# Deepening the layer-norm pipeline of the MLP phase by one unit, with a double-buffered centred activation and a rescheduled MLP loop

A Trainium2 kernel in raw Bass, reviewed for correctness before it was run.

## The reference

~~~python
import numpy as np
import jax
import jax.numpy as jnp
def _softmax(x, axis=-1):
    return jax.nn.softmax(x, axis=axis)
def _gelu(x):
    return jax.nn.gelu(x, approximate=True)
def _silu(x):
    return jax.nn.silu(x)
def _sigmoid(x):
    return jax.nn.sigmoid(x)
def _layernorm(x, axis=-1, eps=1e-05):
    m = jnp.mean(x, axis=axis, keepdims=True)
    v = jnp.var(x, axis=axis, keepdims=True)
    return (x - m) / jnp.sqrt(v + eps)
def _scatter_add(tgt, idx, src, axis=0):
    return tgt.at[idx].add(src)
def _segment_sum(src, seg, n):
    return jax.ops.segment_sum(src, seg, n)
kernel_name = 'mk_conv_seq_d1_conv_nhwc192_r4_ff4c45'
def setup_inputs(seed: int=0):
    np.random.seed(seed)
    _w = jnp.asarray
    def _rec_inputs():
        import jax
        import jax.numpy as jnp
        _gk = jax.random.key(seed)
        x = -0.0001476 + 0.9999 * jax.random.normal(jax.random.fold_in(_gk, 1), (16, 56, 56, 48), jnp.float32)
        return x
    x = _rec_inputs()
    def _L0_conv_setup():
        import jax, jax.numpy as jnp
        import numpy as np
        B = 16
        H = 56
        W = 56
        C = 48
        WS = 7
        SS = 3
        NH = 6
        N = WS * WS
        HD = C // NH
        HID = 4 * C
        NW = H // WS * (W // WS)
        SCALE = HD ** (-0.5)
        EPS = 1e-05
        def _rel_pos_index():
            coords = np.stack(np.meshgrid(np.arange(WS), np.arange(WS), indexing='ij'))
            cf = coords.reshape(2, -1)
            rel = (cf[:, :, None] - cf[:, None, :]).transpose(1, 2, 0)
            rel[:, :, 0] += WS - 1
            rel[:, :, 1] += WS - 1
            rel[:, :, 0] *= 2 * WS - 1
            return jnp.asarray(rel.sum(-1))
        def _attn_mask():
            img = np.zeros((H, W))
            cnt = 0
            for hs in (slice(0, -WS), slice(-WS, -SS), slice(-SS, None)):
                for ws in (slice(0, -WS), slice(-WS, -SS), slice(-SS, None)):
                    img[hs, ws] = cnt
                    cnt += 1
            mw = img.reshape(H // WS, WS, W // WS, WS).transpose(0, 2, 1, 3).reshape(-1, N)
            am = mw[:, None, :] - mw[:, :, None]
            return jnp.asarray(np.where(am != 0, -100.0, 0.0).astype(np.float32))
        RPI = _rel_pos_index()
        MASK = _attn_mask()
        def _ln(x, g, b):
            m = jnp.mean(x, -1, keepdims=True)
            v = jnp.mean(jnp.square(x - m), -1, keepdims=True)
            return (x - m) / jnp.sqrt(v + EPS) * g + b
        key = jax.random.key(seed)
        ks = jax.random.split(key, 16)
        f = jax.random.normal
        return {'x': f(ks[0], (B, H, W, C), jnp.float32), 'norm1_g': jnp.ones((C,), jnp.float32), 'norm1_b': jnp.zeros((C,), jnp.float32), 'qkv_w': f(ks[1], (C, 3 * C), jnp.float32) * 0.02, 'qkv_b': jnp.zeros((3 * C,), jnp.float32), 'rpb_table': f(ks[2], ((2 * WS - 1) * (2 * WS - 1), NH), jnp.float32) * 0.02, 'proj_w': f(ks[3], (C, C), jnp.float32) * 0.02, 'proj_b': jnp.zeros((C,), jnp.float32), 'norm2_g': jnp.ones((C,), jnp.float32), 'norm2_b': jnp.zeros((C,), jnp.float32), 'fc1_w': f(ks[4], (C, HID), jnp.float32) * 0.02, 'fc1_b': jnp.zeros((HID,), jnp.float32), 'fc2_w': f(ks[5], (HID, C), jnp.float32) * 0.02, 'fc2_b': jnp.zeros((C,), jnp.float32)}
    _L0_conv_all = _L0_conv_setup()
    _L0_conv_in = {k: v for k, v in _L0_conv_all.items() if k in ('norm1_g', 'norm1_b', 'qkv_w', 'qkv_b', 'rpb_table', 'proj_w', 'proj_b', 'norm2_g', 'norm2_b', 'fc1_w', 'fc1_b', 'fc2_w', 'fc2_b')}
    del _L0_conv_all
    return {'x': x, 'L0_conv_norm1_g': _L0_conv_in['norm1_g'], 'L0_conv_norm1_b': _L0_conv_in['norm1_b'], 'L0_conv_qkv_w': _L0_conv_in['qkv_w'], 'L0_conv_qkv_b': _L0_conv_in['qkv_b'], 'L0_conv_rpb_table': _L0_conv_in['rpb_table'], 'L0_conv_proj_w': _L0_conv_in['proj_w'], 'L0_conv_proj_b': _L0_conv_in['proj_b'], 'L0_conv_norm2_g': _L0_conv_in['norm2_g'], 'L0_conv_norm2_b': _L0_conv_in['norm2_b'], 'L0_conv_fc1_w': _L0_conv_in['fc1_w'], 'L0_conv_fc1_b': _L0_conv_in['fc1_b'], 'L0_conv_fc2_w': _L0_conv_in['fc2_w'], 'L0_conv_fc2_b': _L0_conv_in['fc2_b']}
def reference(x, L0_conv_norm1_g, L0_conv_norm1_b, L0_conv_qkv_w, L0_conv_qkv_b, L0_conv_rpb_table, L0_conv_proj_w, L0_conv_proj_b, L0_conv_norm2_g, L0_conv_norm2_b, L0_conv_fc1_w, L0_conv_fc1_b, L0_conv_fc2_w, L0_conv_fc2_b):
    import jax
    import jax.numpy as jnp
    def _L0_conv_ref(x, norm1_g, norm1_b, qkv_w, qkv_b, rpb_table, proj_w, proj_b, norm2_g, norm2_b, fc1_w, fc1_b, fc2_w, fc2_b):
        import jax, jax.numpy as jnp
        import numpy as np
        B = 16
        H = 56
        W = 56
        C = 48
        WS = 7
        SS = 3
        NH = 6
        N = WS * WS
        HD = C // NH
        HID = 4 * C
        NW = H // WS * (W // WS)
        SCALE = HD ** (-0.5)
        EPS = 1e-05
        def _rel_pos_index():
            coords = np.stack(np.meshgrid(np.arange(WS), np.arange(WS), indexing='ij'))
            cf = coords.reshape(2, -1)
            rel = (cf[:, :, None] - cf[:, None, :]).transpose(1, 2, 0)
            rel[:, :, 0] += WS - 1
            rel[:, :, 1] += WS - 1
            rel[:, :, 0] *= 2 * WS - 1
            return jnp.asarray(rel.sum(-1))
        def _attn_mask():
            img = np.zeros((H, W))
            cnt = 0
            for hs in (slice(0, -WS), slice(-WS, -SS), slice(-SS, None)):
                for ws in (slice(0, -WS), slice(-WS, -SS), slice(-SS, None)):
                    img[hs, ws] = cnt
                    cnt += 1
            mw = img.reshape(H // WS, WS, W // WS, WS).transpose(0, 2, 1, 3).reshape(-1, N)
            am = mw[:, None, :] - mw[:, :, None]
            return jnp.asarray(np.where(am != 0, -100.0, 0.0).astype(np.float32))
        RPI = _rel_pos_index()
        MASK = _attn_mask()
        def _ln(x, g, b):
            m = jnp.mean(x, -1, keepdims=True)
            v = jnp.mean(jnp.square(x - m), -1, keepdims=True)
            return (x - m) / jnp.sqrt(v + EPS) * g + b
        shortcut = x
        xn = _ln(x, norm1_g, norm1_b)
        xs = jnp.roll(xn, (-SS, -SS), axis=(1, 2))
        xw = xs.reshape(B, H // WS, WS, W // WS, WS, C).transpose(0, 1, 3, 2, 4, 5).reshape(-1, N, C)
        qkv = (xw @ qkv_w + qkv_b).reshape(-1, N, 3, NH, HD).transpose(2, 0, 3, 1, 4)
        q, k, v = (qkv[0], qkv[1], qkv[2])
        attn = jnp.einsum('bhnd,bhmd->bhnm', q * SCALE, k)
        rpb = rpb_table[RPI.reshape(-1)].reshape(N, N, NH).transpose(2, 0, 1)
        attn = attn + rpb[None]
        attn = attn.reshape(B, NW, NH, N, N) + MASK[None, :, None]
        attn = jax.nn.softmax(attn.reshape(-1, NH, N, N), axis=-1)
        out = jnp.einsum('bhnm,bhmd->bnhd', attn, v).reshape(-1, N, C)
        out = out @ proj_w + proj_b
        out = out.reshape(B, H // WS, W // WS, WS, WS, C).transpose(0, 1, 3, 2, 4, 5).reshape(B, H, W, C)
        out = jnp.roll(out, (SS, SS), axis=(1, 2))
        x1 = shortcut + out
        h = _ln(x1, norm2_g, norm2_b)
        h = jax.nn.gelu(h @ fc1_w + fc1_b, approximate=False)
        h = h @ fc2_w + fc2_b
        return x1 + h
    def _gn(v, G=32, eps=1e-05):
        B_, H_, W_, C_ = v.shape
        g = v.reshape(B_, H_, W_, G, C_ // G)
        m = jnp.mean(g, axis=(1, 2, 4), keepdims=True)
        s = jnp.var(g, axis=(1, 2, 4), keepdims=True)
        return ((g - m) / jnp.sqrt(s + eps)).reshape(v.shape)
    def _ln_c(v, eps=1e-06):
        m = jnp.mean(v, axis=-1, keepdims=True)
        s = jnp.var(v, axis=-1, keepdims=True)
        return (v - m) / jnp.sqrt(s + eps)
    def _ln_t(v, eps=1e-05):
        m = jnp.mean(v, axis=-1, keepdims=True)
        s = jnp.var(v, axis=-1, keepdims=True)
        return (v - m) / jnp.sqrt(s + eps)
    def _to_tokens(v):
        B_, H_, W_, C_ = v.shape
        return v.reshape(B_, H_ * W_, C_)
    def _from_tokens(t, like):
        return t.reshape(like.shape)
    x = _L0_conv_ref(x, L0_conv_norm1_g, L0_conv_norm1_b, L0_conv_qkv_w, L0_conv_qkv_b, L0_conv_rpb_table, L0_conv_proj_w, L0_conv_proj_b, L0_conv_norm2_g, L0_conv_norm2_b, L0_conv_fc1_w, L0_conv_fc1_b, L0_conv_fc2_w, L0_conv_fc2_b)
    return x
_drawn_inputs = setup_inputs
def setup_inputs(seed=0):
    import zlib
    import numpy as np
    out = dict(_drawn_inputs(seed))
    spreads = {'L0_conv_norm1_g': (1.0, 0.6),
     'L0_conv_norm1_b': (0.0, 0.8),
     'L0_conv_qkv_b': (0.0, 0.707),
     'L0_conv_proj_b': (0.0, 0.1),
     'L0_conv_norm2_g': (1.0, 0.6),
     'L0_conv_norm2_b': (0.0, 0.8),
     'L0_conv_fc1_b': (0.0, 0.447),
     'L0_conv_fc2_b': (0.0, 0.1)}
    factors = {'L0_conv_qkv_w': 8.0,
     'L0_conv_rpb_table': 8.0,
     'L0_conv_proj_w': 4.682,
     'L0_conv_fc1_w': 2.778}
    for name, (base, spread) in spreads.items():
        noise = np.random.default_rng([zlib.crc32(name.encode()), seed]).standard_normal(out[name].shape)
        drawn = base * np.exp(spread * noise) if base else spread * noise
        out[name] = jnp.asarray(drawn.astype(out[name].dtype))
    for name, factor in factors.items():
        out[name] = (out[name] * factor).astype(out[name].dtype)
    return out
~~~

## The kernel before

This version passed the check below.

Parts that the change does not touch are left out, as marked.

~~~python
import numpy as np
import concourse.bass as bass
from concourse import mybir
from contextlib import ExitStack
B, H, W, C = 16, 56, 56, 48
WS, SS, NH = 7, 3, 6
N = WS * WS
HD = C // NH
HID = 4 * C
NWX = W // WS
EPS = 1e-5
UW = 16
UNITS = B * (H // WS) * NWX // UW
EDGE = UNITS - UNITS // (H // WS)
TOK = UW * N
CH = 7
PT = TOK // CH
HALF = TOK // 2
PAIRS = UW // 2
G, HP = 2, 3
GP = 64
AP_ = GP + N
FULL = 128
KQ = 32
KD = HP * HD
MROW = KQ + KD
HL = 2 * C + 1
COLS = HP * N
CP = HD + 1
SX, SWT = 4096.0, 64.0
SQ = 16.0
SB = SQ * SQ
SM = 4096.0
SV = 64.0
SO = 256.0
LOGP = 8 * float(np.log(2.0))
WQ = 0
WK = FULL
WV = 2 * FULL
WF1 = WV + C
WF1B = WF1 + FULL
WP = WF1B + 2 * FULL
WCOLS = WP + C
HTOK = 4 * PT
TLAG = 3
PLAG = 5
GW = HTOK + FULL - PT
def exists(u):
    return not isinstance(u, int) or 0 <= u < UNITS
def done(u):
    return min(max(u + 1, 0), UNITS) if isinstance(u, int) else u + 1
def wait(engine, semaphore, value):
    if not (isinstance(value, int) and value <= 0):
        engine.wait_ge(semaphore, value)
def t_pair(t, slot):
    return (t - 1, slot - TLAG) if slot >= TLAG else (t - 2, slot - TLAG + PAIRS)
def v_pair(t, slot):
    return (t - 1, slot - PLAG) if slot >= PLAG else (t - 2, slot - PLAG + PAIRS)
def lin_at(t, k):
    if not isinstance(t, int):
        return 6 * t + 1 + k
    return (4 * done(t) + (min(k, 4) if exists(t + 1) else 0) + done(t - 4) + (1 if k > 4 and exists(t - 3) else 0)
            + done(t - 1) + (1 if k > 5 and exists(t) else 0))
def swin_block_kernel(nc, x, weights, gains, shifts, w2, b2, rpb, headrow_d, grow_d, maskt, ident, onescol, out):
    f32, f16 = mybir.dt.float32, mybir.dt.float16
    ALU, ACT, AX = mybir.AluOpType, mybir.ActivationFunctionType, mybir.AxisListType
    ctx = ExitStack()
    with ctx:
        def sb(name, shape, dt, within=ctx):
            return within.enter_context(nc.sbuf_tensor(name, shape, dt))
        def sem(name):
            return ctx.enter_context(nc.semaphore(name))
        xres = sb("xres", [PT, UNITS, CH * C], f32)
        nmean = sb("nmean", [PT, CH], f32)
        xc = sb("xc", [PT, CH, C], f32)
        sq = sb("sq", [PT, CH, C], f32)
        ssum = sb("ssum", [PT, CH], f32)
        var = sb("var", [PT, CH], f32)
        rstd = sb("rstd", [PT, CH], f32)
        mhalf = sb("mhalf", [PT, CH], f32)
        xn = sb("xn", [PT, CH, C], f32)
        xtok = sb("xtok", [PT, CH, FULL], f16)
        wh = sb("wh", [HL, WCOLS], f16)
        wl = sb("wl", [HL, WCOLS], f16)
        w2h = sb("w2h", [128, 3, C], f16)
        w2l = sb("w2l", [128, 3, C], f16)
        b2t = sb("b2t", [PT, C], f32)
        idt = sb("idt", [FULL, FULL], f16)
        banks = [ctx.enter_context(nc.psum_tensor(f"bank{i}", [128, 512], f32)) for i in range(7)]
        psT = ctx.enter_context(nc.psum_tensor("psT", [128, 1024], f16))
        lin, sc, st, po = banks[0], banks[1:3], banks[3:5], banks[5:7]
        s_x = [sem(f"x_loaded{i}") for i in range(2)]
        s_const = sem("constants_loaded")
        s_prep = sem("weights_prepared")
        s_prep_p = sem("shift_products")
        s_link = sem("preparation_chain")
        s_sum = sem("sums_ready")
        s_mean = sem("mean_ready")
        s_xc = sem("centred")
        s_sq = sem("squared")
        s_var = sem("variance_ready")
        s_pow = sem("rstd_ready")
        s_xn = sem("normalized")
        s_xhi = sem("x_high_ready")
        s_xlo = sem("x_low_ready")
        s_xtp = sem("x_transposed")
        s_xT = sem("xT_ready")
        s_lin = sem("lin_full")
        s_linfree = sem("lin_free")
        s_high = sem("qk_high_ready")
        s_vhigh = sem("v_high_ready")
        s_sb = sem("score_operands_ready")
        s_tb = sem("tscore_operands_ready")
        s_qbh = sem("q_low_blocks_ready")
        s_s = sem("scores_full")
        s_max = sem("rowmax_ready")
        s_m16 = sem("m16_ready")
        s_mtp = sem("m_transposed")
        s_mT = sem("mT_ready")
        s_mrow = sem("m_rows_written")
        s_st = sem("tscores_full")
        s_exp = sem("probs_ready")
        s_pl = sem("probs_low_ready")
        s_pv = sem("pv_done")
        s_rsum = sem("rsum_ready")
        s_norm = sem("attention_normalized")
        s_ohi = sem("o_high_ready")
        s_olo = sem("o_low_ready")
        s_otp = sem("o_transposed")
        s_OT = sem("OT_ready")
        s_pads = sem("mlp_pads_ready")
        s_h = sem("hidden_full")
        s_g = sem("gelu_ready")
        s_gl = sem("gelu_low_ready")
        s_x1b = sem("x1_with_bias")
        s_y = sem("y_full")
        s_yo = sem("y_ready")
        s_store = [sem(f"stored{i}") for i in range(2)]
        NCONST = 16 * 14
        def x_of(u):
            return xres[:, bass.ds(u, 1), :].rearrange("p u (c n) -> p (u c) n", n=C)
        def ln_sum(dve, u):
            nc.vector.tensor_reduce(ssum[:, :], x_of(u), AX.X, ALU.add).then_inc(s_sum, 1)
        def ln_mean(dve, n):
            dve.wait_ge(s_sum, 2 * n - 1)
            nc.vector.tensor_scalar(nmean[:, :], ssum[:, :], -1.0 / C, None, ALU.mult).then_inc(s_mean, 1)
        def ln_centre(pool, u, n):
            pool.wait_ge(s_mean, n)
            nc.gpsimd.tensor_tensor(xc[:, :, :], x_of(u), nmean[:, :].unsqueeze(2).to_broadcast([PT, CH, C]),
                                    ALU.add).then_inc(s_xc, 1)
        def ln_square(act, n):
            act.wait_ge(s_xc, n)
            nc.scalar.activation(sq[:, :, :], xc[:, :, :], ACT.Square).then_inc(s_sq, 1)
        def ln_sum_squares(dve, n):
            dve.wait_ge(s_sq, n)
            nc.vector.tensor_reduce(ssum[:, :], sq[:, :, :], AX.X, ALU.add).then_inc(s_sum, 1)
        def ln_variance(dve, n):
            dve.wait_ge(s_sum, 2 * n)
            nc.vector.tensor_scalar(var[:, :], ssum[:, :], 1.0 / C, EPS, ALU.mult, ALU.add).then_inc(s_var, 1)
        def ln_rsqrt(pool, n):
            pool.wait_ge(s_var, n)
            nc.gpsimd.tensor_tensor(rstd[:, :], var[:, :], mhalf[:, :], ALU.pow).then_inc(s_pow, 1)
        def ln_scale(pool, n):
            pool.wait_ge(s_pow, n + 1)
            nc.gpsimd.tensor_tensor(xn[:, :, :], xc[:, :, :], rstd[:, :].unsqueeze(2).to_broadcast([PT, CH, C]),
                                    ALU.mult).then_inc(s_xn, 1)
        def ln_high(act, n):
            act.wait_ge(s_xn, n)
            wait(act, s_xtp, n - 1)
            nc.scalar.activation(xtok[:, :, 0:C], xn[:, :, :], ACT.Copy, scale=SX).then_inc(s_xhi, 1)
        def ln_low(dve, n):
            dve.wait_ge(s_xhi, n)
            nc.vector.scalar_tensor_tensor(xtok[:, :, C:2 * C], xn[:, :, :], SX, xtok[:, :, 0:C],
                                           ALU.mult, ALU.subtract).then_inc(s_xlo, 1)
        def x_transposes(pe, n):
            pe.wait_ge(s_xlo, n)
            for c in range(CH):
                i = nc.tensor.transpose(psT[:, c * PT:(c + 1) * PT], xtok[:, c, :], idt[0:PT, 0:PT])
            i.then_inc(s_xtp, 1)
        actx = ExitStack()
        ctx.enter_context(actx)
        def sba(name, shape, dt):
            return sb(name, shape, dt, actx)
        w32 = sba("w32", [HL, WCOLS], f32)
        gain = sba("gain", [2 * C, 2], f32)
        shift = sba("shift", [C, 2, HL], f32)
        w2f = sba("w2f", [128, 3, C], f32)
        rpb32 = sba("rpb32", [AP_, 2, COLS], f32)
        mask32 = sba("mask32", [AP_, 4, COLS], f32)
        bs_h = sba("bs_h", [AP_, 4, COLS], f16)
        bt_h = sba("bt_h", [AP_, 4, COLS], f16)
        bt_l = sba("bt_l", [AP_, 4, COLS], f16)
        headrow = sba("headrow", [FULL, HP], f32)
        grow = sba("grow", [FULL, G], f32)
        xT = [sba(f"xT{i}", [HL, UW, GP], f16) for i in range(2)]
        QA = [sba(f"QA{i}", [FULL, UW, N], f16) for i in range(2)]
        KA = [sba(f"KA{i}", [FULL, UW, N], f16) for i in range(2)]
        QB = [sba(f"QB{i}", [FULL, UW, N], f16) for i in range(2)]
        QAg = [sba(f"QAg{i}", [FULL, UW, G, GP], f16) for i in range(2)]
        KAh = [sba(f"KAh{i}", [FULL, HP, UW, N], f16) for i in range(2)]
        KAg = [sba(f"KAg{i}", [FULL, UW, G, GP], f16) for i in range(2)]
        QAh = [sba(f"QAh{i}", [FULL, HP, UW, N], f16) for i in range(2)]
        QBh = [sba(f"QBh{i}", [FULL, HP, UW, N], f16) for i in range(2)]
        Vh = [sba(f"Vh{i}", [AP_, 2, PAIRS, HP, G * CP], f16) for i in range(2)]
        Vl = [sba(f"Vl{i}", [AP_, 2, PAIRS, HP, G * CP], f16) for i in range(2)]
        rowmax = sba("rowmax", [AP_, UW, HP], f32)
        m16 = sba("m16", [AP_, FULL], f16)
        mT = sba("mT", [HP * UW, AP_], f16)
# ... lines 209 to 214 left out
        OT = sba("OT", [HL, TOK + FULL - PT], f16)
# ... lines 216 to 219 left out
        def attention_phase(e, step):
            for t in range(-2, TLAG):
                step(t, t % 2, False)
            with e.Fori(3, EDGE - 2, 2) as i:
                step(i, 1, False)
                step(i + 1, 0, False)
            for t in range(EDGE - 1, EDGE + 2):
                step(t, t % 2, False)
            with e.Fori(EDGE + 2, UNITS - 3, 2) as i:
                step(i, 0, True)
                step(i + 1, 1, True)
            for t in range(UNITS - 2, UNITS + 3):
                step(t, t % 2, True)
        def wrapped(u, late):
            return u >= EDGE if isinstance(u, int) else late
        block = actx.enter_context(nc.Block())
        @block.sync
        def _(sp):
            for dst, src in ((w32, weights), (gain, gains), (shift, shifts), (w2f, w2), (b2t, b2), (rpb32, rpb),
                             (mask32, maskt), (idt, ident), (headrow, headrow_d), (grow, grow_d), (Vh[0], onescol[0]),
                             (Vh[1], onescol[0]), (Vl[0], onescol[1]), (Vl[1], onescol[1])):
                sp.dma_start(dst[:], src).then_inc(s_const, 16)
            def load(u, par):
                wait(sp, s_x[par], 8 * (u - par))
                sp.dma_start(xres[:, bass.ds(u, 1), :], x[bass.ds(u, 1), :, :].rearrange("u p n -> p u n")).then_inc(s_x[par], 16)
            for u in range(3):
                load(u, u % 2)
            def step(t, par, late):
                if exists(t + 5) and not late:
                    load(t + 5, 1 - par)
                if isinstance(t, int) and t == EDGE + 1:
                    load(t + 6, par)
                if exists(t - 1):
                    sp.wait_ge(s_mT, done(t - 1))
                    sp.wait_ge(s_qbh, done(t - 1))
                    for g in range(G):
                        sp.dma_start(QBh[1 - par][MROW + g:MROW + g + 1, :, :, :].rearrange("o a w n -> o (a w) n"),
                                     mT[:, g * GP:g * GP + N]).then_inc(s_mrow, 16)
            attention_phase(sp, step)
        @block.gpsimd
        def _(pool):
            nc.gpsimd.memset(mhalf[:, :], -0.5).then_inc(s_pow, 1)
            pool.wait_ge(s_pow, 1)
            pool.wait_ge(s_prep, 1)
            def step(t, par, late):
                def low(u, p):
                    pool.wait_ge(s_exp, PAIRS * u + p + 1)
                    nc.gpsimd.tensor_tensor(pl[p % 4][:, :, :, 0:N].rearrange("p a w n -> p w a n"), p32[p % 4][:, :, :, :],
                                            ph[p % 4][:, :, :, 0:N].rearrange("p a w n -> p w a n"),
                                            ALU.subtract).then_inc(s_pl, 1)
                for s in range(PAIRS):
                    u, p = t_pair(t, s)
                    if exists(u):
                        low(u, p)
                    if exists(t + 2):
                        if s == 1:
                            ln_centre(pool, t + 2, t + 3)
                        if s == 3:
                            ln_rsqrt(pool, t + 3)
                        if s == 4:
                            ln_scale(pool, t + 3)
                    if exists(t) and s >= 5:
                        hp = s - 5
                        dst, src = QBh[par][:, hp, :, :], QB[par]
                        lo = 0
                        if hp == 0:
                            pool.wait_ge(s_linfree, lin_at(t, 0))
                            nc.gpsimd.tensor_tensor(dst[:, 0, :], src[:, 0, :], headrow[:, 0:1].to_broadcast([FULL, N]),
                                                    ALU.mult)
                            lo = 1
                        i = nc.gpsimd.tensor_scalar(dst[:, lo:UW, :].rearrange("p w n -> p (w n)"),
                                                    src[:, lo:UW, :].rearrange("p w n -> p (w n)"),
                                                    headrow[:, hp:hp + 1], 1.0, ALU.mult, ALU.mult)
                        if hp == HP - 1:
                            i.then_inc(s_qbh, 1)
            attention_phase(pool, step)
        @block.scalar
        def _(act):
            act.wait_ge(s_prep, 1)
            def step(t, par, late):
                def qk_high(j):
                    dst = (KA, QA)[j // 2][1 - par][:, 8 * (j % 2):8 * (j % 2) + 8, :].rearrange("p w n -> p (w n)")
                    act.wait_ge(s_lin, lin_at(t, j) + 1)
                    if j == 0:
                        wait(act, s_tb, 4 * done(t - 1))
                    nc.scalar.activation(dst, lin[:, 0:HALF], ACT.Copy, scale=SQ / (SX * SWT)).then_inc(s_high, 1)
                def v_high():
                    act.wait_ge(s_lin, lin_at(t, 5) + 1)
                    wait(act, s_pv, PAIRS * done(t - 2))
                    for w in range(2):
                        for g in range(G):
                            i = nc.scalar.activation(v_dst(Vh, par, w, g), v_src(w, g), ACT.Copy, scale=SV / (SX * SWT))
                    i.then_inc(s_vhigh, 1)
                def exp(u, p):
                    act.wait_ge(s_st, PAIRS * u + p + 1)
                    wait(act, s_pv, PAIRS * u + p - 3)
                    src = st[p % 2][0:AP_, 0:2 * COLS].rearrange("p (w a n) -> p w a n", w=2, n=N)
                    nc.scalar.activation(ph[p % 4][:, :, :, 0:N].rearrange("p a w n -> p w a n"), src, ACT.Exp,
                                         scale=1.0 / SB)
                    nc.scalar.activation(p32[p % 4][:, :, :, :], src, ACT.Exp, scale=1.0 / SB).then_inc(s_exp, 1)
                for s in range(PAIRS):
                    if exists(t + 1) and 1 <= s < 5:
                        qk_high(s - 1)
                    if exists(t) and s == 6:
                        v_high()
                    u, p = t_pair(t, s)
                    if exists(u):
                        exp(u, p)
                    if exists(t - 3) and s == 1:
                        act.wait_ge(s_otp, done(t - 3))
                        nc.scalar.activation(OT[:, 0:TOK].rearrange("p (w n) -> p w n", n=N),
                                             psT[0:HL, :].rearrange("p (w n) -> p w n", n=GP)[:, :, 0:N],
                                             ACT.Copy).then_inc(s_OT, 1)
                    if exists(t + 2) and s == 2:
                        ln_square(act, t + 3)
                    if exists(t) and s in (3, 4):
                        if s == 3:
                            wait(act, s_st, PAIRS * done(t - 2))
                        nc.scalar.activation(QAh[par][:, s - 2, :, :], QA[par][:, :, :], ACT.Copy,
                                             scale=headrow[:, s - 2:s - 1]).then_inc(s_tb, 1)
                    if exists(t + 2) and s == 6:
                        ln_high(act, t + 3)
                    if exists(t - 2) and s == 6:
                        act.wait_ge(s_norm, 2 * done(t - 2))
                        nc.scalar.activation(otok[:, :, 0:C], on[:, :, :], ACT.Copy).then_inc(s_ohi, 1)
                    if exists(t + 2) and s == 7:
                        act.wait_ge(s_xtp, done(t + 2))
                        nc.scalar.activation(xT[par][:, :, 0:N], psT[0:HL, 0:TOK].rearrange("p (w n) -> p w n", n=N),
                                             ACT.Copy).then_inc(s_xT, 1)
            attention_phase(act, step)
        @block.tensor
        def _(pe):
            pe.wait_ge(s_const, NCONST)
            nc.tensor.matmul(banks[0][0:HL, 0:WF1], shift[:, 0, :], w32[0:C, 0:WF1], start=True, stop=True).then_inc(s_prep_p, 1)
            nc.tensor.matmul(banks[1][0:HL, 0:WP - WF1], shift[:, 1, :], w32[0:C, WF1:WP], start=True, stop=True)\
              .then_inc(s_prep_p, 1)
            pe.wait_ge(s_prep, 1)
            def step(t, par, late):
                def lin_free(k):
                    wait(pe, s_linfree, lin_at(t, k))
                def qk_piece(j):
                    col = (WK, WQ)[j // 2]
                    if j == 0:
                        pe.wait_ge(s_xT, done(t + 1))
                    lin_free(j)
                    tok = xT[1 - par][:, 8 * (j % 2):8 * (j % 2) + 8, 0:N]
                    nc.tensor.matmul(lin[:, 0:HALF], wh[:, col:col + FULL], tok, start=True, stop=False)
                    nc.tensor.matmul(lin[:, 0:HALF], wl[:, col:col + FULL], tok, start=False, stop=True).then_inc(s_lin, 1)
                def v_piece():
                    lin_free(5)
                    for p in range(PAIRS):
                        tok = xT[par][:, 2 * p:2 * p + 2, :].rearrange("p w n -> p (w n)")
                        dst = lin[:, p * C:(p + 1) * C]
                        nc.tensor.matmul(dst, tok, wh[:, WV:WV + C], start=True, stop=False)
                        i = nc.tensor.matmul(dst, tok, wl[:, WV:WV + C], start=False, stop=True)
                    i.then_inc(s_lin, 1)
                def bias_pair(bank, table, in_last_strip, p, start):
                    kind = 2 * in_last_strip
                    if p % 4 == 3:
                        src = table[:, kind:kind + 2, :]
                    else:
                        src = table[:, kind:kind + 1, :].to_broadcast([AP_, 2, COLS])
                    nc.tensor.matmul(bank[:, 0:2 * COLS].rearrange("p (w n) -> p w n", w=2), idt[0:AP_, :], src,
                                     start=start, stop=False, skip_group_check=True)
# ... lines 384 to 421 left out
                for s in range(PAIRS):
# ... lines 423 to 442 left out
                    if exists(t - 3) and s == 4:
                        pe.wait_ge(s_OT, done(t - 3))
                        lin_free(4)
                        for c in range(CH):
                            tok = OT[:, c * PT:c * PT + FULL]
                            dst = lin[:, c * C:(c + 1) * C]
# ... lines 449 to 459 left out
        def _(dve):
# ... lines 461 to 501 left out
            def step(t, par, late):
# ... lines 503 to 535 left out
                def normalize(b):
                    dve.wait_ge(s_rsum, 2 * (t - 2) + b + 1)
                    for w in range(2):
# ... lines 539 to 541 left out
                        rs = rsum[r, b, :].rearrange("p (a w g) -> p a w g", w=2, g=G)[:, :, w, :]
                        i = nc.vector.tensor_tensor(dst, o[:, :, :, 0:HD], rs.unsqueeze(3).to_broadcast([N, 4 * HP, G, HD]),
                                                    ALU.mult)
                    i.then_inc(s_norm, 1)
                for s in range(PAIRS):
                    if exists(t + 2) and s == 0:
                        dve.wait_ge(s_x[par], 8 * (t + 2 - par) + 16)
                        ln_sum(dve, t + 2)
                    if exists(t + 2) and s == 3:
                        ln_sum_squares(dve, t + 3)
# ... lines 552 to 572 left out
                                i = blocks(QAg[new][:, :, g, 0:N], QA[new], grow, g)
                            i.then_inc(s_sb, 1)
                    if exists(t - 1) and s == 0:
                        dve.wait_ge(s_mtp, done(t - 1))
                        wait(dve, s_mrow, 16 * G * done(t - 2))
                        nc.vector.tensor_copy(mT[:, :], psT[0:HP * UW, 0:AP_]).then_inc(s_mT, 1)
                    if exists(t - 2) and s == 2:
                        normalize(0)
                    if exists(t - 3) and s == 5:
                        dve.wait_ge(s_lin, lin_at(t, 4) + 1)
                        y = lin[0:PT, 0:CH * C].rearrange("p (c n) -> p c n", n=C)
                        nc.vector.scalar_tensor_tensor(x_of(t - 3), y, 1.0 / (SO * SWT), x_of(t - 3),
                                                       ALU.mult, ALU.add).then_inc(s_linfree, 1)
                    if exists(t) and s == 5:
                        wait(dve, s_st, PAIRS * done(t - 2))
                        for g in range(G):
                            i = blocks(KAg[par][:, :, g, 0:N], KA[par], grow, g)
                        i.then_inc(s_tb, 1)
                    if exists(t - 2) and s == 6:
                        normalize(1)
                    if exists(t) and s == 6:
                        blocks(QAh[par][:, 0, :, :], QA[par], headrow, 0).then_inc(s_tb, 1)
                    if exists(t + 2) and s == 7:
                        ln_low(dve, t + 3)
                    if exists(t) and s == 7:
                        v_low()
                    if exists(t) and s == 7:
                        dve.wait_ge(s_max, PAIRS * done(t))
                        nc.vector.tensor_scalar(m16[:, 0:HP * UW].rearrange("p (a w) -> p a w", a=HP),
                                                rowmax[:, :, :].rearrange("p w a -> p a w"), -1.0 / SM, LOGP * SB / SM,
                                                ALU.mult, ALU.add).then_inc(s_m16, 1)
                    if exists(t - 2) and s == 7:
                        dve.wait_ge(s_ohi, done(t - 2))
                        nc.vector.tensor_tensor(otok[:, :, C:2 * C], on[:, :, :], otok[:, :, 0:C],
                                                ALU.subtract).then_inc(s_olo, 1)
            attention_phase(dve, step)
        actx.close()
        hT = sb("hT", [HL, TOK], f16)
        gel = sb("gel", [128, 3, HTOK], f32)
        gh = [sb(f"gh{i}", [128, 3, GW], f16) for i in range(2)]
        gl = [sb(f"gl{i}", [128, 3, GW], f16) for i in range(2)]
        ybuf = [sb(f"ybuf{i}", [PT, CH * C], f32) for i in range(2)]
        def mlp_phase(e, step):
            for t in range(-2, 4):
                step(t, t % 2)
            with e.Fori(4, UNITS - 3, 2) as i:
                step(i, 0)
                step(i + 1, 1)
            for t in range(UNITS - 2, UNITS + 1):
                step(t, t % 2)
        block = ctx.enter_context(nc.Block())
        @block.sync
        def _(sp):
            def step(t, par):
                if exists(t - 1):
                    sp.wait_ge(s_yo, done(t - 1))
                    sp.dma_start(out[bass.ds(t - 1, 1), :, :].rearrange("u p n -> p (u n)"),
                                 ybuf[1 - par][:, :]).then_inc(s_store[1 - par], 16)
            mlp_phase(sp, step)
            for par in range(2):
                sp.wait_ge(s_store[par], 16 * UNITS // 2)
        @block.gpsimd
        def _(pool):
            def step(t, par):
                if exists(t + 2):
                    n = t + 3 + UNITS
                    ln_centre(pool, t + 2, n)
                    nc.gpsimd.tensor_tensor(x_of(t + 2), x_of(t + 2), b2t[:, :].unsqueeze(1).to_broadcast([PT, CH, C]),
                                            ALU.add).then_inc(s_x1b, 1)
                    ln_rsqrt(pool, n)
                    ln_scale(pool, n)
            mlp_phase(pool, step)
        @block.scalar
        def _(act):
            def step(t, par):
                def gelu(k):
                    act.wait_ge(s_h, 3 * t + k + 1)
                    wait(act, s_gl, 3 * (t - 1) + k + 1)
                    hb = banks[3 * par + k]
                    cols = HTOK if k == 0 else 3 * PT
                    if k == 0:
                        wait(act, s_y, t - 1)
                    for dst in (gh[par], gel):
                        i = nc.scalar.activation(dst[:, k, 0:cols], hb[:, 0:cols], ACT.Gelu, scale=1.0 / (SX * SWT))
                        if k == 2:
                            i = nc.scalar.activation(dst[0:64, k, cols:HTOK], hb[0:64, cols:HTOK], ACT.Gelu,
                                                     scale=1.0 / (SX * SWT))
                    i.then_inc(s_g, 1)
                n = t + 3 + UNITS
                if exists(t):
                    if isinstance(t, int) and t == 0:
                        act.wait_ge(s_pads, 1)
                    gelu(0)
                if exists(t + 2):
                    ln_square(act, n)
                if exists(t + 1):
                    act.wait_ge(s_xtp, n - 1)
                    nc.scalar.activation(hT[:, :], psT[0:HL, 0:TOK], ACT.Copy).then_inc(s_xT, 1)
                if exists(t):
                    gelu(1)
                    gelu(2)
                if exists(t + 2):
                    ln_high(act, n)
            mlp_phase(act, step)
        @block.tensor
        def _(pe):
            def step(t, par):
                if exists(t):
                    pe.wait_ge(s_xT, t + 1 + UNITS)
                    wait(pe, s_g, 3 * (t - 1))
                    for k in range(2):
                        lo, hi = (0, HTOK) if k == 0 else (HTOK, TOK)
                        dst = banks[3 * par + k][:, 0:hi - lo]
                        nc.tensor.matmul(dst, wh[:, WF1:WF1 + FULL], hT[:, lo:hi], start=True, stop=False)
                        nc.tensor.matmul(dst, wl[:, WF1:WF1 + FULL], hT[:, lo:hi], start=False, stop=True).then_inc(s_h, 1)
                    for k in range(2):
                        lo, hi = (0, HTOK) if k == 0 else (HTOK, TOK)
                        col = WF1B + k * FULL
                        for m, wt in enumerate((wh, wl)):
                            i = nc.tensor.matmul(banks[3 * par + 2][:, 0:hi - lo], wt[:, col:col + FULL], hT[:, lo:hi],
                                                 start=(k == 0 and m == 0), stop=(k == 1 and m == 1), skip_group_check=True)
                    i.then_inc(s_h, 1)
                if exists(t + 1):
                    pe.wait_ge(s_xT, t + 1 + UNITS)
                    x_transposes(pe, t + 2 + UNITS)
                if exists(t - 1):
                    pe.wait_ge(s_gl, 3 * t)
                    wait(pe, s_yo, t - 1)
                    for c in range(CH):
                        k, at = c // 4, (c % 4) * PT
                        dst = banks[6][:, c * C:(c + 1) * C]
                        terms = [(a[1 - par], r, wt, j) for r, j in ((k, 0), (2, 1 + k))
                                 for a, wt in ((gh, w2h), (gh, w2l), (gl, w2h))]
                        for m, (a, r, wt, j) in enumerate(terms):
                            i = nc.tensor.matmul(dst, a[:, r, at:at + FULL], wt[:, j, :], start=(m == 0), stop=(m == 5))
                    i.then_inc(s_y, 1)
            mlp_phase(pe, step)
        @block.vector
        def _(dve):
            nc.vector.memset(gel[64:128, 2, 3 * PT:HTOK], 0.0)
            for k in (*gh, *gl):
                i = nc.vector.memset(k[:, :, :], 0.0)
            i.then_inc(s_pads, 1)
            def step(t, par):
                def split(k):
                    dve.wait_ge(s_g, 3 * t + k + 1)
                    cols = 3 * PT if k == 1 else HTOK
                    nc.vector.tensor_tensor(gl[par][:, k, 0:cols], gel[:, k, 0:cols], gh[par][:, k, 0:cols],
                                            ALU.subtract).then_inc(s_gl, 1)
                n = t + 3 + UNITS
                if exists(t + 1):
                    ln_low(dve, n - 1)
                if exists(t + 2):
                    ln_sum(dve, t + 2)
                    ln_mean(dve, n)
                if exists(t):
                    split(0)
                if exists(t + 2):
                    ln_sum_squares(dve, n)
                if exists(t):
                    split(1)
                if exists(t + 2):
                    ln_variance(dve, n)
                if exists(t):
                    split(2)
                if exists(t - 1):
                    dve.wait_ge(s_y, done(t - 1))
                    dve.wait_ge(s_x1b, done(t - 1))
                    wait(dve, s_store[1 - par], 8 * (t - 1 - (1 - par)))
                    nc.vector.scalar_tensor_tensor(ybuf[1 - par][:, :].rearrange("p (c n) -> p c n", n=C),
                                                   banks[6][0:PT, 0:CH * C].rearrange("p (c n) -> p c n", n=C),
                                                   1.0 / SWT, x_of(t - 1), ALU.mult, ALU.add).then_inc(s_yo, 1)
            mlp_phase(dve, step)
def _windows(x):
    x = np.roll(x, (-SS, -SS), axis=(1, 2)).reshape(B, H // WS, WS, NWX, WS, C)
    x = x.transpose(1, 0, 3, 2, 4, 5).reshape(UNITS, CH, PT, C)
    return np.ascontiguousarray(x.transpose(0, 2, 1, 3)).reshape(UNITS, PT, CH * C)
def _image(y):
    y = y.reshape(UNITS, PT, CH, C).transpose(0, 2, 1, 3).reshape(H // WS, B, NWX, WS, WS, C)
    y = y.transpose(1, 0, 3, 2, 4, 5).reshape(B, H, W, C)
    return np.ascontiguousarray(np.roll(y, (SS, SS), axis=(1, 2)))
def _weights(qkv_w, qkv_b, proj_w, proj_b, fc1_w, fc1_b):
    def stack(w, b):
        return np.concatenate([w, w, b[None]], axis=0)
    qkv = stack(qkv_w, qkv_b)
    w = np.zeros((HL, WCOLS), np.float32)
    for k, at in enumerate((WQ, WK)):
        cols = qkv[:, k * C:(k + 1) * C].reshape(HL, HP, G, HD)
        for quadrant in range(4):
            c = at + quadrant * KQ
            w[:, c:c + KD] = cols[:, :, quadrant % 2, :].reshape(HL, KD)
    w[2 * C, WK + MROW:WK + MROW + G] = SM / SQ
    w[:, WV:WV + C] = qkv[:, 2 * C:3 * C]
    fc1 = stack(fc1_w, fc1_b)
    w[:, WF1:WF1 + 128] = fc1[:, 0:128]
    w[:, WF1B:WF1B + 64] = fc1[:, 128:HID]
    w[:, WF1B + FULL + 64:WF1B + 2 * FULL] = fc1[:, 128:HID]
    w[:, WP:WP + C] = stack(proj_w, proj_b)
    return w
def _position_bias(table):
    i = np.arange(N)
    r, c = i // WS, i % WS
    at = (r[:, None] - r[None, :] + WS - 1) * (2 * WS - 1) + (c[:, None] - c[None, :] + WS - 1)
    out = np.zeros((AP_, 2, HP, N), np.float32)
    for g in range(G):
# ... lines 778 to 793 left out
def kernel(**inputs):
    import concourse.bacc as bacc
    from concourse.bass_utils import run_bass_kernel_spmd
    p = {k.replace("L0_conv_", ""): np.asarray(v) for k, v in inputs.items()}
# ... lines 798 to 831 left out
    args = [nc.dram_tensor(f"in_{k}", a.shape, mybir.dt.from_np(a.dtype), kind="ExternalInput").ap()
            for k, a in arrays.items()]
    out = nc.dram_tensor("out_y", (UNITS, PT, CH * C), mybir.dt.float32, kind="ExternalOutput").ap()
# ... lines 835 to 838 left out
~~~

## The change

The second layer norm sat on the critical path of each MLP step, because centring, squaring, variance, rsqrt and scaling of one unit all ran in the same step. The change spreads that chain over two steps. Unit `t + 3` is summed, centred and squared while unit `t + 2` is scaled and its high half is taken. `xc` becomes a pair of buffers indexed by unit parity, the MLP loop starts one step earlier, and a wait on `s_pow` protects `var`, which now lives across a step boundary.

~~~diff
--- before.py
+++ after.py
@@ -71,9 +71,9 @@
         def sem(name):
             return ctx.enter_context(nc.semaphore(name))
         xres = sb("xres", [PT, UNITS, CH * C], f32)
         nmean = sb("nmean", [PT, CH], f32)
-        xc = sb("xc", [PT, CH, C], f32)
+        xc = [sb(f"xc{i}", [PT, CH, C], f32) for i in range(2)]
         sq = sb("sq", [PT, CH, C], f32)
         ssum = sb("ssum", [PT, CH], f32)
         var = sb("var", [PT, CH], f32)
         rstd = sb("rstd", [PT, CH], f32)
@@ -143,15 +143,15 @@
             nc.vector.tensor_reduce(ssum[:, :], x_of(u), AX.X, ALU.add).then_inc(s_sum, 1)
         def ln_mean(dve, n):
             dve.wait_ge(s_sum, 2 * n - 1)
             nc.vector.tensor_scalar(nmean[:, :], ssum[:, :], -1.0 / C, None, ALU.mult).then_inc(s_mean, 1)
-        def ln_centre(pool, u, n):
+        def ln_centre(pool, u, par, n):
             pool.wait_ge(s_mean, n)
-            nc.gpsimd.tensor_tensor(xc[:, :, :], x_of(u), nmean[:, :].unsqueeze(2).to_broadcast([PT, CH, C]),
+            nc.gpsimd.tensor_tensor(xc[par][:, :, :], x_of(u), nmean[:, :].unsqueeze(2).to_broadcast([PT, CH, C]),
                                     ALU.add).then_inc(s_xc, 1)
-        def ln_square(act, n):
+        def ln_square(act, par, n):
             act.wait_ge(s_xc, n)
-            nc.scalar.activation(sq[:, :, :], xc[:, :, :], ACT.Square).then_inc(s_sq, 1)
+            nc.scalar.activation(sq[:, :, :], xc[par][:, :, :], ACT.Square).then_inc(s_sq, 1)
         def ln_sum_squares(dve, n):
             dve.wait_ge(s_sq, n)
             nc.vector.tensor_reduce(ssum[:, :], sq[:, :, :], AX.X, ALU.add).then_inc(s_sum, 1)
         def ln_variance(dve, n):
@@ -159,11 +159,11 @@
             nc.vector.tensor_scalar(var[:, :], ssum[:, :], 1.0 / C, EPS, ALU.mult, ALU.add).then_inc(s_var, 1)
         def ln_rsqrt(pool, n):
             pool.wait_ge(s_var, n)
             nc.gpsimd.tensor_tensor(rstd[:, :], var[:, :], mhalf[:, :], ALU.pow).then_inc(s_pow, 1)
-        def ln_scale(pool, n):
+        def ln_scale(pool, par, n):
             pool.wait_ge(s_pow, n + 1)
-            nc.gpsimd.tensor_tensor(xn[:, :, :], xc[:, :, :], rstd[:, :].unsqueeze(2).to_broadcast([PT, CH, C]),
+            nc.gpsimd.tensor_tensor(xn[:, :, :], xc[par][:, :, :], rstd[:, :].unsqueeze(2).to_broadcast([PT, CH, C]),
                                     ALU.mult).then_inc(s_xn, 1)
         def ln_high(act, n):
             act.wait_ge(s_xn, n)
             wait(act, s_xtp, n - 1)
@@ -272,13 +272,13 @@
                     if exists(u):
                         low(u, p)
                     if exists(t + 2):
                         if s == 1:
-                            ln_centre(pool, t + 2, t + 3)
+                            ln_centre(pool, t + 2, par, t + 3)
                         if s == 3:
                             ln_rsqrt(pool, t + 3)
                         if s == 4:
-                            ln_scale(pool, t + 3)
+                            ln_scale(pool, par, t + 3)
                     if exists(t) and s >= 5:
                         hp = s - 5
                         dst, src = QBh[par][:, hp, :, :], QB[par]
                         lo = 0
@@ -330,9 +330,9 @@
                         nc.scalar.activation(OT[:, 0:TOK].rearrange("p (w n) -> p w n", n=N),
                                              psT[0:HL, :].rearrange("p (w n) -> p w n", n=GP)[:, :, 0:N],
                                              ACT.Copy).then_inc(s_OT, 1)
                     if exists(t + 2) and s == 2:
-                        ln_square(act, t + 3)
+                        ln_square(act, par, t + 3)
                     if exists(t) and s in (3, 4):
                         if s == 3:
                             wait(act, s_st, PAIRS * done(t - 2))
                         nc.scalar.activation(QAh[par][:, s - 2, :, :], QA[par][:, :, :], ACT.Copy,
@@ -612,14 +612,14 @@
         gh = [sb(f"gh{i}", [128, 3, GW], f16) for i in range(2)]
         gl = [sb(f"gl{i}", [128, 3, GW], f16) for i in range(2)]
         ybuf = [sb(f"ybuf{i}", [PT, CH * C], f32) for i in range(2)]
         def mlp_phase(e, step):
-            for t in range(-2, 4):
+            for t in range(-3, 3):
                 step(t, t % 2)
-            with e.Fori(4, UNITS - 3, 2) as i:
-                step(i, 0)
-                step(i + 1, 1)
-            for t in range(UNITS - 2, UNITS + 1):
+            with e.Fori(3, UNITS - 4, 2) as i:
+                step(i, 1)
+                step(i + 1, 0)
+            for t in range(UNITS - 3, UNITS + 1):
                 step(t, t % 2)
         block = ctx.enter_context(nc.Block())
         @block.sync
         def _(sp):
@@ -633,15 +633,17 @@
                 sp.wait_ge(s_store[par], 16 * UNITS // 2)
         @block.gpsimd
         def _(pool):
             def step(t, par):
+                n = t + 4 + UNITS
+                if exists(t + 3):
+                    ln_centre(pool, t + 3, 1 - par, n)
                 if exists(t + 2):
-                    n = t + 3 + UNITS
-                    ln_centre(pool, t + 2, n)
-                    nc.gpsimd.tensor_tensor(x_of(t + 2), x_of(t + 2), b2t[:, :].unsqueeze(1).to_broadcast([PT, CH, C]),
+                    ln_rsqrt(pool, n - 1)
+                    ln_scale(pool, par, n - 1)
+                if exists(t + 3):
+                    nc.gpsimd.tensor_tensor(x_of(t + 3), x_of(t + 3), b2t[:, :].unsqueeze(1).to_broadcast([PT, CH, C]),
                                             ALU.add).then_inc(s_x1b, 1)
-                    ln_rsqrt(pool, n)
-                    ln_scale(pool, n)
             mlp_phase(pool, step)
         @block.scalar
         def _(act):
             def step(t, par):
@@ -657,23 +659,24 @@
                         if k == 2:
                             i = nc.scalar.activation(dst[0:64, k, cols:HTOK], hb[0:64, cols:HTOK], ACT.Gelu,
                                                      scale=1.0 / (SX * SWT))
                     i.then_inc(s_g, 1)
-                n = t + 3 + UNITS
+                n = t + 4 + UNITS
                 if exists(t):
                     if isinstance(t, int) and t == 0:
                         act.wait_ge(s_pads, 1)
                     gelu(0)
-                if exists(t + 2):
-                    ln_square(act, n)
+                if exists(t + 3):
+                    ln_square(act, 1 - par, n)
+                if exists(t):
+                    gelu(1)
                 if exists(t + 1):
-                    act.wait_ge(s_xtp, n - 1)
+                    act.wait_ge(s_xtp, n - 2)
                     nc.scalar.activation(hT[:, :], psT[0:HL, 0:TOK], ACT.Copy).then_inc(s_xT, 1)
                 if exists(t):
-                    gelu(1)
                     gelu(2)
                 if exists(t + 2):
-                    ln_high(act, n)
+                    ln_high(act, n - 1)
             mlp_phase(act, step)
         @block.tensor
         def _(pe):
             def step(t, par):
@@ -718,21 +721,22 @@
                     dve.wait_ge(s_g, 3 * t + k + 1)
                     cols = 3 * PT if k == 1 else HTOK
                     nc.vector.tensor_tensor(gl[par][:, k, 0:cols], gel[:, k, 0:cols], gh[par][:, k, 0:cols],
                                             ALU.subtract).then_inc(s_gl, 1)
-                n = t + 3 + UNITS
+                n = t + 4 + UNITS
                 if exists(t + 1):
-                    ln_low(dve, n - 1)
-                if exists(t + 2):
-                    ln_sum(dve, t + 2)
+                    ln_low(dve, n - 2)
+                if exists(t + 3):
+                    ln_sum(dve, t + 3)
                     ln_mean(dve, n)
                 if exists(t):
                     split(0)
-                if exists(t + 2):
+                if exists(t + 3):
                     ln_sum_squares(dve, n)
                 if exists(t):
                     split(1)
-                if exists(t + 2):
+                if exists(t + 3):
+                    dve.wait_ge(s_pow, n)
                     ln_variance(dve, n)
                 if exists(t):
                     split(2)
                 if exists(t - 1):
~~~

## The check

The check is the build for the chip, then a run in the instruction-level simulator with its race detector on. The run must end, and the outputs must be finite and agree with the reference within bounds. The ways it can end:

A. it passes
B. a data race: two accesses to the same memory (SBUF, PSUM or DRAM) that nothing orders, a PSUM bank conflict among them
C. a semaphore race: a wait that different increments can meet, or an increment or clear that is not ordered with a wait and can change what the wait sees
D. deadlock or hang: instructions wait on each other for ever, whether the build finds the cycle, the simulator stops, or the run times out
E. NaN or inf turns up in an output or on the way
F. wrong values: finite, but they differ from the reference by more than the check allows
G. a read of memory that was never written or still holds another tile's data, or an access out of bounds
H. the build refuses the kernel: no space, an operand or instruction that the hardware rules do not allow, or a check of the builder such as low-precision accumulation
I. the chip stops the program with an error

## The review, before the run

**Loop bounds.** `mlp_phase` now runs -3..2, then `Fori(3, UNITS - 4, 2)` with i = 3..59 (steps 3..60), then 61..64. Every step runs once. Inside the loop t + 3 is at most 63, so the always-true `exists` is right there. Parities hold: -3 % 2 is 1, unit `t + 3` has parity `1 - par`, and unit `t + 2` has parity `par`.

**Counts.** LN number n is t + 4 + 64 for unit t + 3, n - 1 for t + 2 and n - 2 for t + 1. At t = -3, n = 65. `dve.wait_ge(s_pow, n)` needs 65, which is the `mhalf` memset plus 64 attention rsqrts. `s_xtp`, `s_xhi` and `s_xlo` agree on n - 2 = t + 2 + UNITS, the number PE uses.

**`xc`.** `ln_centre` for n overwrites the buffer of n - 2. Its readers were `ln_square` (n - 2), ordered through `s_sq`, `s_sum` and `s_var`, and Pool's own `ln_scale` one step earlier, ordered through `s_xn`, `s_xhi` and `s_mean`. Safe. The attention calls pass `par` for unit t + 2, also right.

**`var`.** Variance n waits for `s_pow` ≥ n, meaning rsqrt n - 1 has read the old value. Safe.

**`nmean`, `sq`, `ssum`.** Mean n follows sum-of-squares n - 1 on DVE, which waited for square n - 1 and so for centre n - 1. Square n waits on centre n, which waits on mean n, after the old `sq` was read. `ssum` reuse is DVE against DVE, read before write in order. Safe.

**`xtok`, `psT`, `hT`, `gh`/`gl`.** `ln_high` n - 1 waits for `s_xtp` n - 2. The `hT` copy still follows the transposes, which PE issues after the fc1 matmuls. Moving `gelu(1)` ahead of that copy needs `s_h`, which PE gives without waiting on the copy, and `s_gl` from the previous step's `split(1)`. No cycle found.

**`xn`, the least trusted place.** It is still a single buffer. Pool writes it in `ln_scale` n - 1 at step t. The old contents (n - 2) are read by ACT `ln_high` at the end of step t - 1 and by DVE `ln_low` at the start of step t. `ln_scale` and `ln_rsqrt` wait only on `s_pow` and `s_var`, and neither says those reads are over.

In steady state the protection is indirect. `ln_centre` for n, earlier in Pool's step, waits on `s_mean` n, and DVE issues that mean after `ln_low` n - 2, which itself waited on `s_xhi`.

At t = 61 that protection is missing. `exists(t + 3)` asks for unit 64 and is false, so Pool skips `ln_centre`. `exists(t + 2)` is unit 63 and true, so Pool goes straight to `ln_rsqrt` and `ln_scale` with n - 1 = 128.

- `s_var` reaches 128 in DVE step 60, between `split(1)` and `split(2)`.
- DVE `ln_low(127)`, reading `xn` of unit 62, is in DVE step 61, after `split(2)` and the output of step 60.
- ACT `ln_high(127)`, also reading `xn`, is last in ACT step 60, after the `hT` copy and `gelu(2)`.
- `s_pow` ≥ 129 is Pool's own increment.

So the write of unit 63 into `xn` has no semaphore path after either read of unit 62. The Trainium skill's architecture overview says engines synchronise only through semaphores, and the per-engine `Fori` shown adds no cross-engine wait. Timing makes it worse: Pool has one tiny pow and one scale, while ACT still has a 784-column copy and four Gelu activations before its read. Unit 62 would probably take unit 63's values.

The old schedule had no such step: centre and scale of a unit shared one `exists(t + 2)`, so every scale was gated by `s_mean`.

**Space.** The extra `xc` costs 1344 bytes per partition. The visible attention tensors with estimates for the omitted ones come to about 190 KiB, under the roughly 208 KiB usable in the skill's SBUF page.

**Numerics.** Formulas and dtypes are unchanged.

The race detector should report the unordered `xn` accesses before any comparison of outputs.

A 5%, B 87%, C 1%, D 2%, E 0%, F 4%, G 0%, H 1%, I 0%.

Forecast: B

## The result

The version failed with a data race.

~~~text
RaceCondition: Single-core race (core 0)
WRITE(ssum) without proper synchronization with prior op READ(ssum) which is DVE instruction #2556, but this WRITE is only synchronized with DVE instructions through #2555.
Prior Instruction I-6930 : DVE TensorScalarPtr wait:S[sums_ready]>=130 out=[dt.float32@var_set:[[7, 112], [1, 7]]] in=[dt.float32@ssum_set:[[7, 112], [1, 7]], 0.020833333333333332, 0.00001] op0=AluOpType.mult reverse0=False op1=AluOpType.add reverse1=False apply_transpose=False is_tensor_scalar_addr=False is_scalar_tensor_tensor=False is_tensor_tensor_scan=False negate_second_output=False  update:S[variance_ready]++1
Current Instruction I-6931 : DVE TensorReduce out=[dt.float32@ssum_set:[[7, 112], [1, 7]]] in=[dt.float32@xres_set+336:[[21504, 112], [48, 7], [1, 48]]] op=AluOpType.add axis=AxisListType.X  update:S[sums_ready]++1
~~~

## The repair

A later version passed the same check. Against the failing version:

~~~diff
--- before.py
+++ after.py
@@ -69,18 +69,19 @@
         def sb(name, shape, dt, within=ctx):
             return within.enter_context(nc.sbuf_tensor(name, shape, dt))
         def sem(name):
             return ctx.enter_context(nc.semaphore(name))
         xres = sb("xres", [PT, UNITS, CH * C], f32)
         nmean = sb("nmean", [PT, CH], f32)
         xc = [sb(f"xc{i}", [PT, CH, C], f32) for i in range(2)]
         sq = sb("sq", [PT, CH, C], f32)
         ssum = sb("ssum", [PT, CH], f32)
+        sqsum = sb("sqsum", [PT, CH], f32)
         var = sb("var", [PT, CH], f32)
         rstd = sb("rstd", [PT, CH], f32)
         mhalf = sb("mhalf", [PT, CH], f32)
         xn = sb("xn", [PT, CH, C], f32)
         xtok = sb("xtok", [PT, CH, FULL], f16)
         wh = sb("wh", [HL, WCOLS], f16)
         wl = sb("wl", [HL, WCOLS], f16)
         w2h = sb("w2h", [128, 3, C], f16)
         w2l = sb("w2l", [128, 3, C], f16)
@@ -147,26 +148,29 @@
         def ln_centre(pool, u, par, n):
             pool.wait_ge(s_mean, n)
             nc.gpsimd.tensor_tensor(xc[par][:, :, :], x_of(u), nmean[:, :].unsqueeze(2).to_broadcast([PT, CH, C]),
                                     ALU.add).then_inc(s_xc, 1)
         def ln_square(act, par, n):
             act.wait_ge(s_xc, n)
             nc.scalar.activation(sq[:, :, :], xc[par][:, :, :], ACT.Square).then_inc(s_sq, 1)
         def ln_sum_squares(dve, n):
             dve.wait_ge(s_sq, n)
-            nc.vector.tensor_reduce(ssum[:, :], sq[:, :, :], AX.X, ALU.add).then_inc(s_sum, 1)
+            wait(dve, s_var, n - 1)
+            nc.vector.tensor_reduce(sqsum[:, :], sq[:, :, :], AX.X, ALU.add).then_inc(s_sum, 1)
         def ln_variance(dve, n):
             dve.wait_ge(s_sum, 2 * n)
-            nc.vector.tensor_scalar(var[:, :], ssum[:, :], 1.0 / C, EPS, ALU.mult, ALU.add).then_inc(s_var, 1)
+            nc.vector.tensor_scalar(var[:, :], sqsum[:, :], 1.0 / C, EPS, ALU.mult, ALU.add).then_inc(s_var, 1)
         def ln_rsqrt(pool, n):
+            wait(pool, s_xn, n - 1)
             pool.wait_ge(s_var, n)
             nc.gpsimd.tensor_tensor(rstd[:, :], var[:, :], mhalf[:, :], ALU.pow).then_inc(s_pow, 1)
         def ln_scale(pool, par, n):
+            wait(pool, s_xlo, n - 1)
             pool.wait_ge(s_pow, n + 1)
             nc.gpsimd.tensor_tensor(xn[:, :, :], xc[par][:, :, :], rstd[:, :].unsqueeze(2).to_broadcast([PT, CH, C]),
                                     ALU.mult).then_inc(s_xn, 1)
         def ln_high(act, n):
             act.wait_ge(s_xn, n)
             wait(act, s_xtp, n - 1)
             nc.scalar.activation(xtok[:, :, 0:C], xn[:, :, :], ACT.Copy, scale=SX).then_inc(s_xhi, 1)
         def ln_low(dve, n):
             dve.wait_ge(s_xhi, n)
~~~

## Which parts matter

Each of these was run through the same check:

- only the part of the repair at lines 78 to 78 (from `var = sb("var", [PT, CH], f32)`) of the failing version: failed with a data race, as before
- only the part of the repair at lines 164 to 164 (from `pool.wait_ge(s_pow, n + 1)`) of the failing version: failed with a data race, as before
- the repair without its part at lines 156 to 161 (from `nc.vector.tensor_reduce(ssum[:, :], sq[:, :, :], AX.X, ALU.add).then_i`) of the failing version: failed with a data race, as before
- the repair without its part at lines 164 to 164 (from `pool.wait_ge(s_pow, n + 1)`) of the failing version: failed with a data race ("RaceCondition: Single-core race (core 0) / WRITE(xn) without proper synchronization with prior op READ(xn) which is DVE instruction #3114, but this WRITE is only synchronized with DVE instructions through #3111. / Prior Instruction I-7157 : DVE TensorScalarPtr wait:S[x_high_ready]>=127 out=[dt.float16@xtok_set+48:[[896, 112], [128, 7], [1, 48]]] in=[dt.float32@xn_set:[[336, 112], [1, 336]], 4096, dt.float16@xtok_set:[[896, 112], [128, 7], [1, 48]]] op0=AluOpType.mult reverse0=False op1=AluOpType.subtract reverse1=False apply_transpose=False is_tensor_sca")

## Why

**The fault.** `ssum` is one buffer used twice per layer norm. `ln_sum` writes the row sums and `ln_mean` reads them. Then `ln_sum_squares` overwrites it and `ln_variance` reads that. The next `ln_sum` writes it again. All five run on DVE, and `ln_sum` has no wait of its own.

In the old schedule the cover came from elsewhere. DVE step t began with `ln_low(dve, n - 1)` and then summed LN n. That `ln_low` waits on `s_xhi`, which follows `s_xn`, `s_pow` and `s_var` for the same LN. So variance n - 1 was known complete before `ssum` was rewritten.

The change makes the leading call `ln_low(dve, n - 2)`, followed by `ln_sum(dve, t + 3)` for LN n. It now proves only variance n - 2. Variance n - 1, issued one step earlier, is left uncovered.

**The message.** The prior instruction waits for `S[sums_ready]>=130`, that is 2 × 65, so it is variance 65. That is unit 0, at t = -3. The write reads `xres_set+336`; one unit is CH × C = 336 elements, so it is the sum of unit 1, at t = -2. At these steps `exists(t + 1)`, `exists(t)` and `exists(t - 1)` are false, so nothing stands between the two, and their numbers, I-6930 and I-6931, are adjacent.

By reading, the gap recurs later. `s_xhi` ≥ n - 2 and the `s_g`, `s_y`, `s_x1b` and `s_store` waits lead back only to DVE work before variance n - 1. No run isolates a later trip.

**What the repair does.**
- `sqsum` takes the square sums, so the last reader of `ssum` is `ln_mean`. That read is covered: `ln_sum_squares` waits on `s_sq`, which follows `s_xc` and `s_mean`.
- `wait(dve, s_var, n - 1)` orders the previous variance's read before `sqsum` is rewritten. The separate `sqsum`, with `ln_mean`'s read of `ssum` covered, cures the reported race with real ordering.
- `wait(pool, s_xlo, n - 1)` cures a second race. `s_xlo` follows `ln_low`, which itself waited on `s_xhi`, so one wait covers both readers of `xn`.
- `wait(pool, s_xn, n - 1)` orders the previous `ln_scale` read of `rstd` before the next pow. By reading, that order is also missing at t = 61, where Pool skips `ln_centre`.

**What the runs decide.** Declaring `sqsum` alone, or adding the `s_xlo` wait alone, leaves the race as before. So does the repair without lines 156 to 161, which hold the `sqsum` uses and the `s_var` and `s_xn` waits. The repair without the `s_xlo` wait fails on `xn`, against the DVE read that waited for `S[x_high_ready]>=127`. The failing version therefore held at least two races, and the `ssum` one was reported first.

**Not settled.** The `s_var` and `s_xn` waits were never removed singly. Keeping one `ssum` and putting `wait(dve, s_var, n - 1)` in `ln_sum`, with the two Pool waits, would by reading order the same reads; not run.

## On a chip

Whether the reported `ssum` race does harm is not settled: the Trainium skill's VectorE page measures stale results for a same-engine read-after-write without a semaphore, but this is a later write after an earlier read of seven elements per partition, and nothing shown measures that order. The `xn` race behind it is the likelier to corrupt values, because by the code Pool at t = 61 may write while ACT and DVE still have to read, and no semaphore makes it wait for those reads.

## The review in hindsight

The letter was right, but the race the tool reported is one the review had cleared. The wrong step is "`ssum` reuse is DVE against DVE, read before write in order. Safe." It took program order on one engine for completion order, and did not ask which semaphore proves variance n - 1 finished before the sum of LN n.

The diff showed the answer. `ln_low(dve, n - 1)` became `ln_low(dve, n - 2)` directly ahead of `ln_sum`, and at t = -2 even that call is skipped. The kernel also waits on its own engine's semaphores elsewhere, as in `dve.wait_ge(s_sum, 2 * n - 1)`, a sign that order alone was not being relied on.

The race the review did name is real. Its trace of t = 61, where `ln_scale` 128 overwrites `xn` ahead of `ln_low(127)`, matches the run of the repair without the `s_xlo` wait: a write of `xn` against the DVE read waiting for `S[x_high_ready]>=127`. It was hidden behind the earlier `ssum` report.

## What to carry to other kernels

When a pipeline is deepened by a stage, list every single-buffered intermediate and name the semaphore that proves its last reader done, including where reader and writer share an engine. A wait that used to cover stage n - 1 may cover only n - 2 after the shift. Check prologue and epilogue steps apart from the steady state, because guards there can skip the instruction that carried the ordering. A race report may name only the first of several races: here removing the `ssum` race without the `s_xlo` wait exposed one on `xn`.
